# A change to a kernel

A Trainium2 kernel in raw Bass. Each change is traced through the code before it is run; then its result is given, and at the end why.

## The inputs

From the reference program:

~~~python
kernel_name = 'mk_flamingo_gated_d1_seqx_r8_e16fd3'
~~~

The reference program's inputs, by name, type and shape:

~~~text
x: float32 [32, 64, 128]
ctx_1024: float32 [32, 64, 128]
g_xattn: float32 [1]
g_ffn: float32 [1]
L0_xattn_w_q: float32 [128, 128]
L0_xattn_w_k: float32 [128, 128]
L0_xattn_w_v: float32 [128, 128]
L0_xattn_w_o: float32 [128, 128]
L0_ffn_Wr: float32 [128, 8]
L0_ffn_Wg: float32 [8, 128, 64]
L0_ffn_Wu: float32 [8, 128, 64]
L0_ffn_Wd: float32 [8, 64, 128]
L0_ffn_Sg: float32 [128, 128]
L0_ffn_Su: float32 [128, 128]
L0_ffn_Sd: float32 [128, 128]
L0_ffn_expert_bias: float32 [8]
~~~

## The kernel

This version passes the check below.

~~~python
from contextlib import ExitStack
import concourse.bass as bass
from concourse import mybir
F32 = mybir.dt.float32
F32R = mybir.dt.float32r
U32 = mybir.dt.uint32
ALU = mybir.AluOpType
ACT = mybir.ActivationFunctionType
AX = mybir.AxisListType
P = 128
SEQ = 64
SEQS = P // SEQ
HEADS, HD = 16, 8
PAIRS = HEADS // 2
QUADS = 4
SCALE = HD ** -0.5
EPS = 1e-5
EXPERTS, FE, FS = 8, 64, 128
F0 = 6 * FE
F1 = 2 * FE + FS
FALL = F0 + F1
CHUNKS = FALL // P
FILL = {(0, -1): 4, (0, 0): 4, (1, 0): 4, (0, 1): 0, (1, 1): 2, (3, 2): 9, (2, 3): 2}
C_ID, C_MASK, C_IOTA, C_ONES, C_END = 0, 128, 132, 140, 204
A_Q, A_K, A_V, A_O, A_END = 0, 128, 256, 384, 512
E_G0, E_U0, E_R = 0, F0, 2 * F0
E_G1 = E_R + EXPERTS
E_U1 = E_G1 + F1
E_D = E_U1 + F1
E_END = E_D + CHUNKS * P
def block_kernel(nc, x, ctxT, gates, consts, w_attn, w_ffn, expert_bias, out):
    n_tiles = x.shape[0] // P
    x_tiles = x.rearrange("(t p) d -> p t d", p=P)
    out_tiles = out.rearrange("(t p) d -> t p d", p=P)
    last = n_tiles - 1
    with ExitStack() as stack:
        def sbuf(name, shape, dt=F32):
            return stack.enter_context(nc.sbuf_tensor(name, shape, dt))
        def sem(name):
            return stack.enter_context(nc.semaphore(name))
        cst = sbuf("cst", [P, C_END])
        wa = sbuf("wa", [P, A_END])
        we = sbuf("we", [P, E_END])
        we_hi = sbuf("we_hi", [P, E_D], F32R)
        we_lo = sbuf("we_lo", [P, E_D], F32R)
        bias = sbuf("bias", [P, EXPERTS])
        g_in = sbuf("g_in", [P, 2])
        g_tanh = sbuf("g_tanh", [P, 2])
        zeros = sbuf("zeros", [P, P])
        pows = sbuf("pows", [P, 3])
        ident = cst[:, C_ID:C_ID + P]
        head_mask = cst[:, C_MASK:C_MASK + 4]
        iota = cst[:, C_IOTA:C_IOTA + EXPERTS]
        x_all = sbuf("x_all", [P, n_tiles, P])
        ctx = sbuf("ctx", [P, 2, P])
        st1 = sbuf("st1", [P, 6])
        mv1 = sbuf("mv1", [P, 2])
        ve1 = sbuf("ve1", [P, 1])
        rstd1 = sbuf("rstd1", [P, 1])
        xln = sbuf("xln", [P, 2, P])
        xlnT = sbuf("xlnT", [P, P])
        qT = sbuf("qT", [P, 2, P])
        kT = sbuf("kT", [P, P])
        km = sbuf("km", [P, 2, SEQS, 4, SEQ])
        vx = sbuf("vx", [P, 2, SEQS * QUADS, 2, 48])
        row_max = sbuf("row_max", [P, HEADS])
        probs = sbuf("probs", [P, 2, HEADS, SEQ])
        pT = sbuf("pT", [P, PAIRS, P])
        rden = sbuf("rden", [P, P])
        oT = sbuf("oT", [P, P])
        st2 = sbuf("st2", [P, 6])
        mv2 = sbuf("mv2", [P, 2])
        ve2 = sbuf("ve2", [P, 1])
        rstd2 = sbuf("rstd2", [P, 1])
        x2ln = sbuf("x2ln", [P, P])
        x2h = sbuf("x2h", [P, P], F32R)
        x2l = sbuf("x2l", [P, P], F32R)
        logits = sbuf("logits", [P, EXPERTS])
        top = sbuf("top", [P, 8])
        top_at = sbuf("top_at", [P, 8], U32)
        top_atf = sbuf("top_atf", [P, 8])
        e21 = sbuf("e21", [P, 1])
        den2 = sbuf("den2", [P, 1])
        half_p = sbuf("half_p", [P, 2])
        pick = sbuf("pick", [P, 2, EXPERTS])
        rw = sbuf("rw", [P, EXPERTS + FS // FE])
        th = sbuf("th", [P, FALL])
        sg = sbuf("sg", [P, FALL])
        hu = sbuf("hu", [P, FALL])
        hw = sbuf("hw", [P, FALL])
        hT = sbuf("hT", [P, CHUNKS, P])
        def bank(name):
            return stack.enter_context(nc.psum_tensor(name, [P, 512], F32))
        ps_s = stack.enter_context(nc.psum_tensor("ps_s", [P, HEADS, SEQ], F32))
        ps_t = [bank("ps_t0"), bank("ps_t1")]
        ps_g, ps_u, ps_qkv, ps_o = bank("ps_g"), bank("ps_u"), bank("ps_qkv"), bank("ps_o")
        Q, K, V, Y2 = (ps_qkv[:, P * i:P * (i + 1)] for i in range(4))
        O, X2T, Y1 = (ps_o[:, P * i:P * (i + 1)] for i in range(3))
        XT = ps_t[0][:, 3 * P:4 * P]
        D = ps_t[1][:, 0:P]
        consts_in, attn_in, ffn_in, small_in = sem("consts_in"), sem("attn_in"), sem("ffn_in"), sem("small_in")
        x_in = [sem("x_in0"), sem("x_in1"), sem("x_in2")]
        ctx_in = [sem("ctx_in0"), sem("ctx_in1")]
        stored = sem("stored")
        zeros_set = sem("zeros_set")
        we_hi_ready, we_lo_ready = sem("we_hi_ready"), sem("we_lo_ready")
        pows_ready, vx_zeroed, rw_half, gates_ready = sem("pows_ready"), sem("vx_zeroed"), sem("rw_half"), sem("gates_ready")
        st1_done, mv1_ready, rstd1_ready, ve1_done, xln_ready = sem("st1_done"), sem("mv1_ready"), sem("rstd1_ready"), sem("ve1_done"), sem("xln_ready")
        xT_ready, xlnT_ready, qkv_ready = sem("xT_ready"), sem("xlnT_ready"), sem("qkv_ready")
        kT_ready, vx_ready, km_ready = sem("kT_ready"), sem("vx_ready"), sem("km_ready")
        s_half_done, scores_ready = sem("s_half_done"), sem("scores_ready")
        max_done = [sem("max_done0"), sem("max_done1")]
        shifted = [sem("shifted0"), sem("shifted1")]
        probs_ready = [sem("probs_ready0"), sem("probs_ready1")]
        pT_ready = [sem("pT_ready0"), sem("pT_ready1")]
        pT_copied = [sem("pT_copied0"), sem("pT_copied1")]
        den_ready, rden_done, pv_ready, oT_ready, y1_ready = sem("den_ready"), sem("rden_done"), sem("pv_ready"), sem("oT_ready"), sem("y1_ready")
        x1_done, st2_done, mv2_ready, ve2_done, rstd2_ready = sem("x1_done"), sem("st2_done"), sem("mv2_ready"), sem("ve2_done"), sem("rstd2_ready")
        x2ln_ready, x2T_ready, x2h_ready, x2l_ready = sem("x2ln_ready"), sem("x2T_ready"), sem("x2h_ready"), sem("x2l_ready")
        g_ready = [sem("g_ready0"), sem("g_ready1")]
        u_ready = [sem("u_ready0"), sem("u_ready1")]
        th_ready = [sem("th_ready0"), sem("th_ready1")]
        sg_done = [sem("sg_done0"), sem("sg_done1")]
        hu_ready = [sem("hu_ready0"), sem("hu_ready1")]
        hw_ready = [sem("hw_ready0"), sem("hw_ready1")]
        logits_done, top_done, top_ready, e21_ready = sem("logits_done"), sem("top_done"), sem("top_ready"), sem("e21_ready")
        den2_done, p1_done, p2_done = sem("den2_done"), sem("p1_done"), sem("p2_done")
        picked, rw_done = sem("picked"), sem("rw_done")
        hT_ready = [sem("hT_ready0"), sem("hT_ready1")]
        hT_copied = [sem("hT_copied0"), sem("hT_copied1")]
        y2_ready, out_ready = sem("y2_ready"), sem("out_ready")
        block = stack.enter_context(nc.Block())
        def wait(eng, semaphore, value):
            if isinstance(value, int) and value <= 0:
                return
            eng.wait_ge(semaphore, value)
        def wait_apart(eng, semaphore, value, settled):
            if not isinstance(value, int):
                eng.wait_ge(settled, 1)
            wait(eng, semaphore, value)
        def run_steps(eng, step, ending_step=None):
            for s in range(-2, 4):
                step(s, s)
            with eng.Fori(4, last - 2, 2) as s:
                step(s, 4)
                step(s + 1, 5)
            for s in range(last - 1, last + 1):
                step(s, s)
            for s in range(last + 1, last + 5):
                (ending_step or step)(s, s)
        def exists(t):
            return 0 <= t <= last
        def tile_of(array, t):
            return array[:, bass.ds(t, 1), :].rearrange("p o d -> p (o d)")
        part = [slice(0, F0), slice(F0, FALL)]
        g_cols = [slice(E_G0, E_G0 + F0), slice(E_G1, E_G1 + F1)]
        u_cols = [slice(E_U0, E_U0 + F0 + EXPERTS), slice(E_U1, E_U1 + F1)]
        width = [F0, F1]
        chunks = [range(F0 // P), range(F0 // P, CHUNKS)]
        s_banks = [ps_s[:, 8 * c:8 * c + 8, :].rearrange("p h k -> p (h k)") for c in range(2)]
        def gu_banks(f, k):
            return s_banks if f == 1 and k == last else (ps_g, ps_u)
        def probs_bank(c, k):
            return s_banks[c] if k == last else ps_t[c][:]
        def den_bank(k):
            return s_banks[0][:, 0:P] if k == last else D
        def v_window(slot, b, pair):
            c = pair % 2
            return vx[:, slot, QUADS * b + pair // 2, :, :].rearrange("p c w -> p (c w)")[:, 32 * c:32 * c + 32]
        loads = [slice(0, 2), slice(2, 4), slice(4, n_tiles)]
        def weigh(eng, t, k, f):
            if f == 0 or k == last:
                wait(eng, rw_done, t + 1)
            wait(eng, hu_ready[f], t + 1)
            e0, e1 = part[f].start // FE, part[f].stop // FE
            eng.tensor_tensor(hw[:, part[f]].rearrange("p (e f) -> p e f", f=FE),
                              hu[:, part[f]].rearrange("p (e f) -> p e f", f=FE),
                              rw[:, e0:e1].rearrange("p (e o) -> p e o", o=1).broadcast_to([P, e1 - e0, FE]),
                              ALU.mult).then_inc(hw_ready[f], 1)
        @block.sync
        def _(sp):
            def load_x(i):
                sp.dma_start(x_all[:, loads[i], :], x_tiles[:, loads[i], :]).then_inc(x_in[i], 16)
            def load_context(t, k):
                if k >= 2:
                    wait(sp, qkv_ready, t - 1)
                sp.dma_start(ctx[:, k % 2, :], ctxT[:, bass.ds(t * P, P)]).then_inc(ctx_in[k % 2], 16)
            def store(t, k):
                wait(sp, out_ready, t + 1)
                sp.dma_start(out_tiles[bass.ds(t, 1), :, :].rearrange("o p d -> p (o d)"), tile_of(x_all, t)).then_inc(stored, 16)
            load_x(0)
            sp.dma_start(wa[:], w_attn).then_inc(attn_in, 16)
            def step(s, k):
                if exists(k + 2):
                    load_context(s + 2, k + 2)
                if k == -1:
                    load_x(1)
                    load_x(2)
                if exists(k - 4):
                    store(s - 4, k - 4)
            run_steps(sp, step)
            sp.wait_ge(stored, 16 * n_tiles)
        @block.scalar
        def _(act):
            act.dma_start(cst[:], consts).then_inc(consts_in, 16)
            act.dma_start(g_in[:], gates.partition_broadcast(P)).then_inc(small_in, 16)
            act.dma_start(bias[:], expert_bias.partition_broadcast(P)).then_inc(small_in, 16)
            act.dma_start(we[:], w_ffn).then_inc(ffn_in, 16)
            act.wait_ge(small_in, 32)
            act.activation(g_tanh[:], g_in[:], ACT.Tanh).then_inc(gates_ready, 1)
            act.wait_ge(vx_zeroed, 1)
            def copy_norm(t, k):
                wait(act, xT_ready, t + 1)
                act.copy(xlnT[:], XT).then_inc(xlnT_ready, 1)
            def copy_queries_and_keys(t, k):
                wait(act, qkv_ready, t + 1)
                act.copy(qT[:, k % 2, :], Q)
                act.copy(kT[:], K).then_inc(kT_ready, 1)
            def copy_values(t, k):
                if k >= 2:
                    wait(act, pv_ready, t - 1)
                for h2 in range(2):
                    rows = slice(SEQ * h2, SEQ * (h2 + 1))
                    v_copy = act.copy(vx[rows, k % 2, :, :, HD * h2:HD * (h2 + 1)],
                                      V[rows, :].rearrange("p (bg c d) -> p bg c d", c=2, d=HD))
                v_copy.then_inc(vx_ready, 1)
            def exponentials(t, k, c):
                wait(act, shifted[c], t + 1)
                half = probs[:, k % 2, 8 * c:8 * c + 8, :]
                act.activation(half, half, ACT.Exp, scale=SCALE).then_inc(probs_ready[c], 1)
            def copy_probs(t, k, c):
                wait(act, pT_ready[c], t + 1)
                act.copy(pT[:, 4 * c:4 * c + 4, :], probs_bank(c, k).rearrange("p (c t) -> p c t", t=P)).then_inc(pT_copied[c], 1)
            def copy_second_norm(t, k):
                wait(act, x2T_ready, t + 1)
                act.copy(x2h[:], X2T).then_inc(x2h_ready, 1)
            def tanh(t, k, f):
                wait(act, g_ready[f], t + 1)
                act.activation(th[:, part[f]], gu_banks(f, k)[0][:, 0:width[f]], ACT.Tanh, scale=0.5).then_inc(th_ready[f], 1)
            def top_ratio(t, k):
                wait(act, top_ready, t + 1)
                act.activation(e21[:], top[:, 0:1], ACT.Exp, bias=top[:, 1:2], scale=-1.0).then_inc(e21_ready, 1)
            def copy_products(t, k, f):
                wait(act, hT_ready[f], t + 1)
                act.copy(hT[:, chunks[f][0]:chunks[f][-1] + 1, :],
                         ps_t[f][:, 0:len(chunks[f]) * P].rearrange("p (c t) -> p c t", t=P)).then_inc(hT_copied[f], 1)
            def step(s, k):
                if exists(k - 3):
                    copy_products(s - 3, k - 3, 0)
                if exists(k - 2):
                    copy_second_norm(s - 2, k - 2)
                if exists(k - 3):
                    copy_products(s - 3, k - 3, 1)
                if exists(k - 1) and k <= last:
                    copy_probs(s - 1, k - 1, 0)
                if exists(k + 1):
                    copy_queries_and_keys(s + 1, k + 1)
                if exists(k - 1) and k <= last:
                    copy_probs(s - 1, k - 1, 1)
                if exists(k - 2):
                    tanh(s - 2, k - 2, 0)
                    top_ratio(s - 2, k - 2)
                if exists(k + 1):
                    copy_values(s + 1, k + 1)
                if exists(k + 2):
                    copy_norm(s + 2, k + 2)
                if exists(k):
                    exponentials(s, k, 0)
                    exponentials(s, k, 1)
                if exists(k - 2):
                    tanh(s - 2, k - 2, 1)
                if k == last:
                    copy_probs(k, k, 0)
                    copy_probs(k, k, 1)
            run_steps(act, step)
        @block.gpsimd
        def _(pool):
            pool.memset(pows[:, 0:1], -0.5)
            pool.memset(pows[:, 2:3], EPS)
            pool.memset(pows[:, 1:2], -1.0).then_inc(pows_ready, 1)
            pool.memset(rw[:], 0.5).then_inc(rw_half, 1)
            pool.wait_ge(pows_ready, 1)
            pool.wait_ge(rw_half, 1)
            pool.wait_ge(consts_in, 16)
            def inverse_root(t, mv, ve, rstd, mv_ready, ve_done, rstd_ready):
                wait(pool, mv_ready, t + 1)
                pool.tensor_tensor(ve[:], mv[:, 1:2], pows[:, 2:3], ALU.add).then_inc(ve_done, 1)
                wait(pool, ve_done, t + 1)
                pool.tensor_tensor(rstd[:], ve[:], pows[:, 0:1], ALU.pow).then_inc(rstd_ready, 1)
            def masked_keys(t, k):
                wait(pool, kT_ready, t + 1)
                keys = kT[:].rearrange("p (b o k) -> p b o k", b=SEQS, o=1).broadcast_to([P, SEQS, 4, SEQ])
                mask = head_mask.rearrange("p (o j u) -> p o j u", o=1, u=1).broadcast_to([P, SEQS, 4, SEQ])
                pool.tensor_tensor(km[:, k % 2, :, :, :], keys, mask, ALU.mult).then_inc(km_ready, 1)
            def router_weights(t, k):
                wait_apart(pool, e21_ready, t + 1, pows_ready)
                pool.tensor_scalar(den2[:], e21[:], 2.0, 2.0, ALU.mult, ALU.add).then_inc(den2_done, 1)
                wait(pool, den2_done, t + 1)
                pool.tensor_tensor(half_p[:, 0:1], den2[:], pows[:, 1:2], ALU.pow).then_inc(p1_done, 1)
                wait_apart(pool, top_ready, t + 1, pows_ready)
                pool.tensor_copy(top_atf[:], top_at[:])
                wait(pool, p1_done, t + 1)
                pool.tensor_tensor(half_p[:, 1:2], e21[:], half_p[:, 0:1], ALU.mult).then_inc(p2_done, 1)
                wait_apart(pool, p2_done, t + 1, pows_ready)
                for i in range(2):
                    pick_i = pool.tensor_scalar(pick[:, i, :], iota, top_atf[:, i:i + 1], half_p[:, i:i + 1],
                                                ALU.is_equal, ALU.mult)
                pick_i.then_inc(picked, 1)
                wait(pool, picked, t + 1)
                pool.tensor_tensor(rw[:, 0:EXPERTS], pick[:, 0, :], pick[:, 1, :], ALU.add).then_inc(rw_done, 1)
            def step(s, k):
                if exists(k - 2):
                    inverse_root(s - 2, mv2, ve2, rstd2, mv2_ready, ve2_done, rstd2_ready)
                if exists(k - 3) and k - 3 < last:
                    weigh(pool, s - 3, k - 3, 1)
                if exists(k + 2):
                    inverse_root(s + 2, mv1, ve1, rstd1, mv1_ready, ve1_done, rstd1_ready)
                if exists(k + 1):
                    masked_keys(s + 1, k + 1)
                if exists(k - 2):
                    router_weights(s - 2, k - 2)
                    weigh(pool, s - 2, k - 2, 0)
            run_steps(pool, step)
        @block.vector
        def _(dve):
            dve.memset(zeros[:], 0.0).then_inc(zeros_set, 1)
            dve.memset(vx[:], 0.0).then_inc(vx_zeroed, 1)
            def split_weights():
                dve.wait_ge(ffn_in, 16)
                dve.tensor_copy(we_hi[:], we[:, 0:E_D]).then_inc(we_hi_ready, 1)
                dve.wait_ge(we_hi_ready, 1)
                dve.tensor_tensor(we_lo[:], we[:, 0:E_D], we_hi[:].bitcast(F32), ALU.subtract).then_inc(we_lo_ready, 1)
            def first_stats(t, k):
                for i, tiles in enumerate(loads):
                    if k == tiles.start:
                        dve.wait_ge(x_in[i], 16)
                dve.bn_stats(st1[:], tile_of(x_all, t)).then_inc(st1_done, 1)
            def first_mean(t, k):
                if not exists(k - 4):
                    dve.wait_ge(st1_done, k + 1)
                dve.bn_aggr(mv1[:], st1[:]).then_inc(mv1_ready, 1)
            def first_norm(t, k):
                wait(dve, rstd1_ready, t + 1)
                dve.tensor_scalar(xln[:, k % 2, :], tile_of(x_all, t), mv1[:, 0:1], rstd1[:, 0:1], ALU.subtract, ALU.mult) \
                   .then_inc(xln_ready, 1)
            def maximum(t, k, c):
                if c == 0:
                    wait(dve, scores_ready, t + 1)
                heads = slice(8 * c, 8 * c + 8)
                dve.tensor_reduce(row_max[:, heads], ps_s[:, heads, :], AX.X, ALU.max).then_inc(max_done[c], 1)
            def shift(t, k, c):
                wait(dve, max_done[c], t + 1)
                heads = slice(8 * c, 8 * c + 8)
                dve.tensor_tensor(probs[:, k % 2, heads, :], ps_s[:, heads, :],
                                  row_max[:, heads].rearrange("p (h o) -> p h o", o=1).broadcast_to([P, 8, SEQ]),
                                  ALU.subtract).then_inc(shifted[c], 1)
            def inverse_denominators(t, k):
                wait(dve, den_ready, t + 1)
                dve.reciprocal(rden[:], den_bank(k)).then_inc(rden_done, 1)
            def attention_output(t, k):
                wait(dve, pv_ready, t + 1)
                wait(dve, rden_done, t + 1)
                dve.tensor_tensor(oT[:], O, rden[:], ALU.mult).then_inc(oT_ready, 1)
            def first_residual(t, k):
                if k == 0:
                    dve.wait_ge(gates_ready, 1)
                wait(dve, y1_ready, t + 1)
                dve.scalar_tensor_tensor(tile_of(x_all, t), Y1, g_tanh[:, 0:1], tile_of(x_all, t),
                                         ALU.mult, ALU.add).then_inc(x1_done, 1)
            def second_stats(t, k):
                wait_apart(dve, x1_done, t + 1, gates_ready)
                dve.bn_stats(st2[:], tile_of(x_all, t)).then_inc(st2_done, 1)
            def second_mean(t, k):
                wait_apart(dve, st2_done, t + 1, gates_ready)
                dve.bn_aggr(mv2[:], st2[:]).then_inc(mv2_ready, 1)
            def second_norm(t, k):
                wait(dve, rstd2_ready, t + 1)
                dve.tensor_scalar(x2ln[:], tile_of(x_all, t), mv2[:, 0:1], rstd2[:, 0:1], ALU.subtract, ALU.mult) \
                   .then_inc(x2ln_ready, 1)
            def second_norm_rest(t, k):
                wait(dve, x2h_ready, t + 1)
                dve.tensor_tensor(x2l[:], X2T, x2h[:].bitcast(F32), ALU.subtract).then_inc(x2l_ready, 1)
            def router_top(t, k):
                if k == 0:
                    dve.wait_ge(small_in, 32)
                wait(dve, u_ready[0], t + 1)
                dve.tensor_tensor(logits[:], ps_u[:, F0:F0 + EXPERTS], bias[:], ALU.add).then_inc(logits_done, 1)
                wait_apart(dve, logits_done, t + 1, gates_ready)
                dve.max(top[:], logits[:]).then_inc(top_done, 1)
            def router_index(t, k):
                wait_apart(dve, top_done, t + 1, gates_ready)
                dve.max_index(top_at[:], top[:], logits[:]).then_inc(top_ready, 1)
            def gated(t, k, f):
                wait(dve, th_ready[f], t + 1)
                dve.scalar_tensor_tensor(sg[:, part[f]], th[:, part[f]], 1.0, gu_banks(f, k)[0][:, 0:width[f]],
                                         ALU.add, ALU.mult).then_inc(sg_done[f], 1)
            def gated_up(t, k, f):
                if f == 1:
                    wait(dve, u_ready[f], t + 1)
                wait(dve, sg_done[f], t + 1)
                dve.tensor_tensor(hu[:, part[f]], sg[:, part[f]], gu_banks(f, k)[1][:, 0:width[f]], ALU.mult) \
                   .then_inc(hu_ready[f], 1)
            def second_residual(t, k):
                wait(dve, y2_ready, t + 1)
                dve.scalar_tensor_tensor(tile_of(x_all, t), Y2, g_tanh[:, 1:2], tile_of(x_all, t),
                                         ALU.mult, ALU.add).then_inc(out_ready, 1)
            def step(s, k):
                if exists(k + 2):
                    first_stats(s + 2, k + 2)
                if exists(k - 2):
                    first_residual(s - 2, k - 2)
                    second_stats(s - 2, k - 2)
                if exists(k - 3):
                    gated(s - 3, k - 3, 1)
                if exists(k - 2):
                    second_mean(s - 2, k - 2)
                if exists(k - 3):
                    gated_up(s - 3, k - 3, 1)
                    if k - 3 == last:
                        weigh(dve, s - 3, k - 3, 1)
                if exists(k - 2):
                    second_norm(s - 2, k - 2)
                if exists(k - 4):
                    second_residual(s - 4, k - 4)
                if exists(k + 2):
                    first_mean(s + 2, k + 2)
                if exists(k):
                    maximum(s, k, 0)
                if exists(k - 2):
                    second_norm_rest(s - 2, k - 2)
                if exists(k):
                    maximum(s, k, 1)
                    shift(s, k, 0)
                if k - 1 == last:
                    inverse_denominators(s - 1, k - 1)
                    attention_output(s - 1, k - 1)
                if exists(k - 2):
                    router_top(s - 2, k - 2)
                if exists(k):
                    shift(s, k, 1)
                if exists(k - 2):
                    router_index(s - 2, k - 2)
                if exists(k + 2):
                    first_norm(s + 2, k + 2)
                if exists(k - 1) and k <= last:
                    inverse_denominators(s - 1, k - 1)
                    attention_output(s - 1, k - 1)
                if exists(k - 2):
                    gated(s - 2, k - 2, 0)
                    gated_up(s - 2, k - 2, 0)
                if k == -1:
                    split_weights()
            run_steps(dve, step)
        @block.tensor
        def _(pe):
            def keep_warm(count, bank):
                for _ in range(count):
                    pe.matmul(bank[:, 0:P], zeros[:], zeros[:], start=True, stop=True)
            def norm_transposed(t, k):
                if k == 0:
                    pe.wait_ge(consts_in, 16)
                wait(pe, xln_ready, t + 1)
                pe.transpose(XT, xln[:, k % 2, :], ident).then_inc(xT_ready, 1)
            def projections(t, k):
                if k == 0:
                    pe.wait_ge(attn_in, 16)
                wait(pe, ctx_in[k % 2], (t - (k % 2)) * 8 + 16)
                if exists(k - 5):
                    wait(pe, out_ready, t - 4)
                else:
                    wait(pe, vx_ready, t)
                wait(pe, xlnT_ready, t + 1)
                pe.matmul(K, wa[:, A_K:A_K + P], ctx[:, k % 2, :], start=True, stop=True)
                pe.matmul(Q, wa[:, A_Q:A_Q + P], xlnT[:], start=True, stop=True)
                for b in range(SEQS):
                    for h2 in range(2):
                        mm = pe.matmul(V[SEQ * h2:SEQ * (h2 + 1), SEQ * b:SEQ * (b + 1)],
                                       ctx[:, k % 2, SEQ * b:SEQ * (b + 1)], wa[:, A_V + SEQ * h2:A_V + SEQ * (h2 + 1)],
                                       start=True, stop=True, tile_position=(0, SEQ * h2))
                mm.then_inc(qkv_ready, 1)
            def scores(t, k, half):
                if half == 0:
                    if k == last:
                        wait(pe, shifted[1], t)
                    wait(pe, km_ready, t + 1)
                else:
                    wait(pe, s_half_done, t + 1)
                for b in range(SEQS):
                    for quad in (half, half + 2):
                        rows = slice(32 * quad, 32 * quad + 32)
                        cols = slice(SEQ * b, SEQ * (b + 1))
                        mm = pe.matmul(ps_s[cols, 4 * quad:4 * quad + 4, :], qT[rows, k % 2, cols], km[rows, k % 2, b, :, :],
                                       start=True, stop=True, tile_position=(32 * quad, SEQ * b))
                mm.then_inc(scores_ready if half else s_half_done, 1)
            def probs_transposed(t, k, c):
                if c == 0 and not exists(k - 2):
                    wait(pe, xlnT_ready, min(t + 3, n_tiles))
                if exists(k - 2) and k < last:
                    wait(pe, hT_copied[c], t - 1)
                wait(pe, probs_ready[c], t + 1)
                for i in range(4):
                    h = 8 * c + 2 * i
                    mm = pe.transpose(probs_bank(c, k)[:, P * i:P * (i + 1)],
                                      probs[:, k % 2, h:h + 2, :].rearrange("p h k -> p (h k)"), ident)
                mm.then_inc(pT_ready[c], 1)
            def denominators(t, k):
                wait(pe, pT_copied[0], t + 1)
                wait(pe, pT_copied[1], t + 1)
                for c in range(2):
                    for quad in range(QUADS):
                        mm = pe.matmul(den_bank(k)[32 * quad:32 * quad + 32, :], cst[:, C_ONES + 32 * c:C_ONES + 32 * (c + 1)],
                                       pT[:, 2 * quad + c, :], start=(c == 0), stop=(c == 1), tile_position=(0, 32 * quad))
                mm.then_inc(den_ready, 1)
            def weighted_values(t, k):
                if k < 4:
                    wait(pe, vx_ready, t + 1)
                if k == last:
                    wait(pe, x2l_ready, t)
                for b in range(SEQS):
                    cols = slice(SEQ * b, SEQ * (b + 1))
                    for c in range(2):
                        for quad in range(QUADS):
                            pair = 2 * quad + c
                            mm = pe.matmul(O[32 * quad:32 * quad + 32, cols], v_window(k % 2, b, pair), pT[:, pair, cols],
                                           start=(c == 0), stop=(c == 1), tile_position=(0, 32 * quad))
                mm.then_inc(pv_ready, 1)
            def output_projection(t, k):
                wait(pe, oT_ready, t + 1)
                pe.matmul(Y1, oT[:], wa[:, A_O:A_O + P], start=True, stop=True).then_inc(y1_ready, 1)
            def second_norm_transposed(t, k):
                wait(pe, x2ln_ready, t + 1)
                pe.transpose(X2T, x2ln[:], ident).then_inc(x2T_ready, 1)
            def three_passes(ps, cols, ready):
                out_cols = ps[:, 0:cols.stop - cols.start]
                pe.matmul(out_cols, x2h[:], we_lo[:, cols], start=True, stop=False)
                pe.matmul(out_cols, x2h[:], we_hi[:, cols], start=False, stop=False)
                pe.matmul(out_cols, x2l[:], we_hi[:, cols], start=False, stop=True).then_inc(ready, 1)
            def gate(t, k, f):
                if f == 1 and k < last:
                    wait(pe, sg_done[0], t + 1)
                three_passes(gu_banks(f, k)[0], g_cols[f], g_ready[f])
            def up(t, k, f):
                if f == 0:
                    if k == 0:
                        pe.wait_ge(we_lo_ready, 1)
                    wait(pe, x2l_ready, t + 1)
                elif k < last:
                    wait(pe, hu_ready[0], t + 1)
                three_passes(gu_banks(f, k)[1], u_cols[f], u_ready[f])
            def products_transposed(t, k, f):
                if f == 0 and k + 4 <= last:
                    wait(pe, xlnT_ready, t + 5)
                wait(pe, hw_ready[f], t + 1)
                for i, c in enumerate(chunks[f]):
                    mm = pe.transpose(ps_t[f][:, P * i:P * (i + 1)], hw[:, P * c:P * (c + 1)], ident)
                mm.then_inc(hT_ready[f], 1)
            def down(t, k, f):
                if f == 0:
                    if exists(k + 4):
                        wait(pe, vx_ready, t + 5)
                    elif exists(k - 1):
                        wait(pe, out_ready, t)
                wait(pe, hT_copied[f], t + 1)
                for c in chunks[f]:
                    mm = pe.matmul(Y2, hT[:, c, :], we[:, E_D + P * c:E_D + P * (c + 1)],
                                   start=(c == 0), stop=(c == CHUNKS - 1))
                if f == 1:
                    mm.then_inc(y2_ready, 1)
            pe.wait_ge(zeros_set, 1)
            keep_warm(9, ps_u)
            def step(s, k):
                if exists(k):
                    scores(s, k, 1)
                if exists(k - 1):
                    probs_transposed(s - 1, k - 1, 0)
                if exists(k - 2):
                    second_norm_transposed(s - 2, k - 2)
                if exists(k - 3):
                    products_transposed(s - 3, k - 3, 1)
                if exists(k + 1):
                    projections(s + 1, k + 1)
                keep_warm(FILL.get((0, k), 0), ps_g)
                if exists(k - 1):
                    probs_transposed(s - 1, k - 1, 1)
                keep_warm(FILL.get((1, k), 0), ps_g)
                if exists(k - 2):
                    up(s - 2, k - 2, 0)
                    gate(s - 2, k - 2, 0)
                if exists(k - 1):
                    denominators(s - 1, k - 1)
                    weighted_values(s - 1, k - 1)
                if exists(k + 2):
                    norm_transposed(s + 2, k + 2)
                if exists(k + 1):
                    scores(s + 1, k + 1, 0)
                if exists(k - 3):
                    down(s - 3, k - 3, 0)
                if exists(k - 1):
                    output_projection(s - 1, k - 1)
                if exists(k - 2):
                    gate(s - 2, k - 2, 1)
                if exists(k - 3):
                    down(s - 3, k - 3, 1)
                if exists(k - 2):
                    up(s - 2, k - 2, 1)
                if k == last:
                    probs_transposed(k, k, 0)
                    probs_transposed(k, k, 1)
                if exists(k - 2):
                    products_transposed(s - 2, k - 2, 0)
            def ending_step(s, k):
                if exists(k - 2):
                    second_norm_transposed(s - 2, k - 2)
                if exists(k - 3):
                    products_transposed(s - 3, k - 3, 1)
                if exists(k - 1):
                    denominators(s - 1, k - 1)
                if exists(k - 3):
                    keep_warm(FILL.get((2, k - last), 0), ps_g)
                    down(s - 3, k - 3, 0)
                if exists(k - 1):
                    weighted_values(s - 1, k - 1)
                if exists(k - 2):
                    up(s - 2, k - 2, 0)
                    gate(s - 2, k - 2, 0)
                if exists(k - 3):
                    down(s - 3, k - 3, 1)
                if exists(k - 1):
                    output_projection(s - 1, k - 1)
                if exists(k - 2):
                    gate(s - 2, k - 2, 1)
                    up(s - 2, k - 2, 1)
                    keep_warm(FILL.get((3, k - last), 0), ps_t[0])
                    products_transposed(s - 2, k - 2, 0)
            run_steps(pe, step, ending_step)
def kernel(x, ctx_1024, g_xattn, g_ffn, L0_xattn_w_q, L0_xattn_w_k, L0_xattn_w_v, L0_xattn_w_o, L0_ffn_Wr,
           L0_ffn_Wg, L0_ffn_Wu, L0_ffn_Wd, L0_ffn_Sg, L0_ffn_Su, L0_ffn_Sd, L0_ffn_expert_bias):
    import numpy as np
    import concourse.bacc as bacc
    from concourse.bass_utils import run_bass_kernel_spmd
    shape = x.shape
    rows = shape[0] * shape[1]
    consts = np.zeros((P, C_END), np.float32)
    r = np.arange(P)
    consts[r, C_ID + r] = 1
    consts[r, C_MASK + r % 32 // HD] = 1
    consts[:, C_IOTA:C_IOTA + EXPERTS] = np.arange(EXPERTS)
    for c in range(2):
        for d in range(HD):
            consts[r, C_ONES + 32 * c + 16 * c + HD * (r // SEQ) + d] = 1
    wv = np.asarray(L0_xattn_w_v).reshape(PAIRS, 2, HD, P).transpose(1, 0, 2, 3).reshape(P, P)
    w_attn = np.concatenate([np.asarray(L0_xattn_w_q).T, np.asarray(L0_xattn_w_k).T, wv.T, np.asarray(L0_xattn_w_o).T], axis=1)
    def features(w, shared):
        return np.concatenate([np.asarray(w).transpose(1, 0, 2).reshape(P, EXPERTS * FE), np.asarray(shared)], axis=1)
    wg, wu = features(L0_ffn_Wg, L0_ffn_Sg), features(L0_ffn_Wu, L0_ffn_Su)
    wd = np.concatenate([np.asarray(L0_ffn_Wd).reshape(EXPERTS * FE, P), np.asarray(L0_ffn_Sd)], axis=0)
    wd = wd.reshape(CHUNKS, P, P).transpose(1, 0, 2).reshape(P, CHUNKS * P)
    w_ffn = np.concatenate([wg[:, :F0], wu[:, :F0], np.asarray(L0_ffn_Wr), wg[:, F0:], wu[:, F0:], wd], axis=1)
    arrays = {
        "x": np.asarray(x).reshape(rows, P),
        "ctxT": np.asarray(ctx_1024).reshape(rows, P).T,
        "gates": np.concatenate([np.asarray(g_xattn), np.asarray(g_ffn)]),
        "consts": consts,
        "w_attn": w_attn,
        "w_ffn": w_ffn,
        "expert_bias": np.asarray(L0_ffn_expert_bias),
    }
    arrays = {k: np.ascontiguousarray(v) for k, v in arrays.items()}
    nc = bacc.Bacc("TRN2", target_bir_lowering=False, num_devices=1)
    args = [nc.dram_tensor(k, v.shape, mybir.dt.from_np(v.dtype), kind="ExternalInput").ap() for k, v in arrays.items()]
    out = nc.dram_tensor("out", (rows, P), F32, kind="ExternalOutput").ap()
    block_kernel(nc, *args, out)
    got = run_bass_kernel_spmd(nc, [arrays], core_ids=[0])
    return got.results[0]["out"].reshape(shape)
~~~

## The check

Each version is built for the chip and then run in the instruction-level simulator with its race detector on. The run must end, and the outputs must be finite and agree with the reference within bounds. A version can fail by a data race, a semaphore race, a deadlock, NaN or inf, wrong values, a read of memory that it has not written, or a refusal by the build. The simulator fills memory that was never written with NaN and refuses most reads of bytes that still belong to an earlier tile. The race detector takes semaphore waits and drains, with what follows from them, as order. Queue order serves between TensorE's matmuls and transposes, except in the row-tile case below; on another engine it does not order a compute instruction's write after an earlier compute instruction's read, whatever the distance. It also counts as data races, when nothing orders them, two engines on one PSUM bank and 32-partition quadrant, reads included; two matmuls from different row tiles of one tiling mode into one bank and quadrant; and two Pool instructions in which different Q7 cores both read or both write the same 16 partitions, the cores being counted from each operand's start partition. A wait on an engine's compute instruction covers its earlier compute instructions. Most reads of SBUF or PSUM bytes last written under another tensor's name are refused, padding included.

## Change 1, to the kernel above

~~~diff
--- before.py
+++ after.py
@@ -20,7 +20,7 @@
 F1 = 2 * FE + FS
 FALL = F0 + F1
 CHUNKS = FALL // P
-FILL = {(0, -1): 4, (0, 0): 4, (1, 0): 4, (0, 1): 0, (1, 1): 2, (3, 2): 9, (2, 3): 2}
+FILL = {(0, -1): 4, (0, 0): 4, (1, 0): 4, (0, 1): 0, (1, 1): 2, 3: 5, 2: 2}
 C_ID, C_MASK, C_IOTA, C_ONES, C_END = 0, 128, 132, 140, 204
 A_Q, A_K, A_V, A_O, A_END = 0, 128, 256, 384, 512
 E_G0, E_U0, E_R = 0, F0, 2 * F0
@@ -138,7 +138,7 @@
             if not isinstance(value, int):
                 eng.wait_ge(settled, 1)
             wait(eng, semaphore, value)
-        def run_steps(eng, step, ending_step=None):
+        def run_steps(eng, step, ending):
             for s in range(-2, 4):
                 step(s, s)
             with eng.Fori(4, last - 2, 2) as s:
@@ -146,8 +146,7 @@
                 step(s + 1, 5)
             for s in range(last - 1, last + 1):
                 step(s, s)
-            for s in range(last + 1, last + 5):
-                (ending_step or step)(s, s)
+            ending()
         def exists(t):
             return 0 <= t <= last
         def tile_of(array, t):
@@ -169,7 +168,7 @@
             return vx[:, slot, QUADS * b + pair // 2, :, :].rearrange("p c w -> p (c w)")[:, 32 * c:32 * c + 32]
         loads = [slice(0, 2), slice(2, 4), slice(4, n_tiles)]
         def weigh(eng, t, k, f):
-            if f == 0 or k == last:
+            if f == 0 or k >= last - 1:
                 wait(eng, rw_done, t + 1)
             wait(eng, hu_ready[f], t + 1)
             e0, e1 = part[f].start // FE, part[f].stop // FE
@@ -198,7 +197,10 @@
                     load_x(2)
                 if exists(k - 4):
                     store(s - 4, k - 4)
-            run_steps(sp, step)
+            def ending():
+                for t in range(last - 3, last + 1):
+                    store(t, t)
+            run_steps(sp, step, ending)
             sp.wait_ge(stored, 16 * n_tiles)
         @block.scalar
         def _(act):
@@ -251,11 +253,11 @@
                     copy_second_norm(s - 2, k - 2)
                 if exists(k - 3):
                     copy_products(s - 3, k - 3, 1)
-                if exists(k - 1) and k <= last:
+                if exists(k - 1):
                     copy_probs(s - 1, k - 1, 0)
                 if exists(k + 1):
                     copy_queries_and_keys(s + 1, k + 1)
-                if exists(k - 1) and k <= last:
+                if exists(k - 1):
                     copy_probs(s - 1, k - 1, 1)
                 if exists(k - 2):
                     tanh(s - 2, k - 2, 0)
@@ -272,7 +274,22 @@
                 if k == last:
                     copy_probs(k, k, 0)
                     copy_probs(k, k, 1)
-            run_steps(act, step)
+            def ending():
+                t = last - 1
+                copy_products(t - 1, t - 1, 0)
+                copy_second_norm(t, t)
+                copy_products(t - 1, t - 1, 1)
+                tanh(t, t, 0)
+                top_ratio(t, t)
+                tanh(t, t, 1)
+                copy_second_norm(last, last)
+                tanh(last, last, 0)
+                top_ratio(last, last)
+                tanh(last, last, 1)
+                for t in (last - 1, last):
+                    copy_products(t, t, 0)
+                    copy_products(t, t, 1)
+            run_steps(act, step, ending)
         @block.gpsimd
         def _(pool):
             pool.memset(pows[:, 0:1], -0.5)
@@ -306,12 +323,14 @@
                     pick_i = pool.tensor_scalar(pick[:, i, :], iota, top_atf[:, i:i + 1], half_p[:, i:i + 1],
                                                 ALU.is_equal, ALU.mult)
                 pick_i.then_inc(picked, 1)
+                if k == last:
+                    wait(pool, hw_ready[1], t)
                 wait(pool, picked, t + 1)
                 pool.tensor_tensor(rw[:, 0:EXPERTS], pick[:, 0, :], pick[:, 1, :], ALU.add).then_inc(rw_done, 1)
             def step(s, k):
                 if exists(k - 2):
                     inverse_root(s - 2, mv2, ve2, rstd2, mv2_ready, ve2_done, rstd2_ready)
-                if exists(k - 3) and k - 3 < last:
+                if exists(k - 3):
                     weigh(pool, s - 3, k - 3, 1)
                 if exists(k + 2):
                     inverse_root(s + 2, mv1, ve1, rstd1, mv1_ready, ve1_done, rstd1_ready)
@@ -320,7 +339,16 @@
                 if exists(k - 2):
                     router_weights(s - 2, k - 2)
                     weigh(pool, s - 2, k - 2, 0)
-            run_steps(pool, step)
+            def ending():
+                t = last - 1
+                inverse_root(t, mv2, ve2, rstd2, mv2_ready, ve2_done, rstd2_ready)
+                weigh(pool, t - 1, t - 1, 1)
+                inverse_root(last, mv2, ve2, rstd2, mv2_ready, ve2_done, rstd2_ready)
+                router_weights(t, t)
+                weigh(pool, t, t, 0)
+                router_weights(last, last)
+                weigh(pool, last, last, 0)
+            run_steps(pool, step, ending)
         @block.vector
         def _(dve):
             dve.memset(zeros[:], 0.0).then_inc(zeros_set, 1)
@@ -416,8 +444,6 @@
                     second_mean(s - 2, k - 2)
                 if exists(k - 3):
                     gated_up(s - 3, k - 3, 1)
-                    if k - 3 == last:
-                        weigh(dve, s - 3, k - 3, 1)
                 if exists(k - 2):
                     second_norm(s - 2, k - 2)
                 if exists(k - 4):
@@ -431,9 +457,6 @@
                 if exists(k):
                     maximum(s, k, 1)
                     shift(s, k, 0)
-                if k - 1 == last:
-                    inverse_denominators(s - 1, k - 1)
-                    attention_output(s - 1, k - 1)
                 if exists(k - 2):
                     router_top(s - 2, k - 2)
                 if exists(k):
@@ -442,7 +465,7 @@
                     router_index(s - 2, k - 2)
                 if exists(k + 2):
                     first_norm(s + 2, k + 2)
-                if exists(k - 1) and k <= last:
+                if exists(k - 1):
                     inverse_denominators(s - 1, k - 1)
                     attention_output(s - 1, k - 1)
                 if exists(k - 2):
@@ -450,7 +473,40 @@
                     gated_up(s - 2, k - 2, 0)
                 if k == -1:
                     split_weights()
-            run_steps(dve, step)
+            def ending():
+                t = last - 1
+                first_residual(t, t)
+                second_stats(t, t)
+                gated(t - 1, t - 1, 1)
+                second_mean(t, t)
+                gated_up(t - 1, t - 1, 1)
+                second_norm(t, t)
+                second_residual(t - 2, t - 2)
+                second_norm_rest(t, t)
+                inverse_denominators(last, last)
+                attention_output(last, last)
+                router_top(t, t)
+                router_index(t, t)
+                first_residual(last, last)
+                second_stats(last, last)
+                gated(t, t, 0)
+                second_mean(last, last)
+                gated_up(t, t, 0)
+                gated(t, t, 1)
+                second_norm(last, last)
+                gated_up(t, t, 1)
+                second_residual(t - 1, t - 1)
+                second_norm_rest(last, last)
+                router_top(last, last)
+                weigh(dve, t, t, 1)
+                router_index(last, last)
+                for f in range(2):
+                    gated(last, last, f)
+                    gated_up(last, last, f)
+                weigh(dve, last, last, 1)
+                second_residual(t, t)
+                second_residual(last, last)
+            run_steps(dve, step, ending)
         @block.tensor
         def _(pe):
             def keep_warm(count, bank):
@@ -543,6 +599,8 @@
                 if f == 0:
                     if k == 0:
                         pe.wait_ge(we_lo_ready, 1)
+                    if k == last:
+                        wait(pe, hu_ready[1], t)
                     wait(pe, x2l_ready, t + 1)
                 elif k < last:
                     wait(pe, hu_ready[0], t + 1)
@@ -608,31 +666,35 @@
                     probs_transposed(k, k, 1)
                 if exists(k - 2):
                     products_transposed(s - 2, k - 2, 0)
-            def ending_step(s, k):
-                if exists(k - 2):
-                    second_norm_transposed(s - 2, k - 2)
-                if exists(k - 3):
-                    products_transposed(s - 3, k - 3, 1)
-                if exists(k - 1):
-                    denominators(s - 1, k - 1)
-                if exists(k - 3):
-                    keep_warm(FILL.get((2, k - last), 0), ps_g)
-                    down(s - 3, k - 3, 0)
-                if exists(k - 1):
-                    weighted_values(s - 1, k - 1)
-                if exists(k - 2):
-                    up(s - 2, k - 2, 0)
-                    gate(s - 2, k - 2, 0)
-                if exists(k - 3):
-                    down(s - 3, k - 3, 1)
-                if exists(k - 1):
-                    output_projection(s - 1, k - 1)
-                if exists(k - 2):
-                    gate(s - 2, k - 2, 1)
-                    up(s - 2, k - 2, 1)
-                    keep_warm(FILL.get((3, k - last), 0), ps_t[0])
-                    products_transposed(s - 2, k - 2, 0)
-            run_steps(pe, step, ending_step)
+            def ending():
+                t = last - 1
+                second_norm_transposed(t, t)
+                products_transposed(t - 1, t - 1, 1)
+                denominators(last, last)
+                down(t - 1, t - 1, 0)
+                weighted_values(last, last)
+                up(t, t, 0)
+                gate(t, t, 0)
+                down(t - 1, t - 1, 1)
+                output_projection(last, last)
+                gate(t, t, 1)
+                up(t, t, 1)
+                second_norm_transposed(last, last)
+                up(last, last, 0)
+                gate(last, last, 0)
+                gate(last, last, 1)
+                up(last, last, 1)
+                for f in range(2):
+                    products_transposed(t, t, f)
+                for f in range(2):
+                    down(t, t, f)
+                keep_warm(FILL[3], ps_t[0])
+                for f in range(2):
+                    products_transposed(last, last, f)
+                keep_warm(FILL[2], ps_g)
+                for f in range(2):
+                    down(last, last, f)
+            run_steps(pe, step, ending)
 def kernel(x, ctx_1024, g_xattn, g_ffn, L0_xattn_w_q, L0_xattn_w_k, L0_xattn_w_v, L0_xattn_w_o, L0_ffn_Wr,
            L0_ffn_Wg, L0_ffn_Wu, L0_ffn_Wd, L0_ffn_Sg, L0_ffn_Su, L0_ffn_Sd, L0_ffn_expert_bias):
     import numpy as np
~~~

### Trace

1. The hunks in order.
 - `FILL` gains the int keys 3 and 2 and loses two tuple keys.
 - `run_steps` takes `ending` and calls it once in place of four tail steps.
 - `weigh` waits for `rw_done` when `k >= last - 1`.
 - SP's ending does the four last stores.
 - ACT's ending lists its copies, tanh and `top_ratio`.
 - Pool adds `wait(pool, hw_ready[1], t)` before the `rw` write at `k == last`, and gets an ending.
 - DVE gets an ending that weighs part 1 of tiles `last - 1` and `last`.
 - PE's `up` waits for `hu_ready[1]` at `k == last`. PE's ending places `up`/`gate` of `last` before `products_transposed(t, t, f)`, with `t = last - 1`.
 The buffers concerned are `hw`, `hu`, `rw`, `hT`, `ps_g`, `ps_u`, `ps_s`, `ps_t`, `ps_o` and `ps_qkv`.

2. Python and shapes. All five engines pass `ending`, and it takes no argument. The remaining `FILL.get((0, k), 0)` and `FILL.get((1, k), 0)` keep their tuple keys, and `FILL[3]`, `FILL[2]` exist. No operand is new in shape or engine. In the loop k is 4 or 5, so the new `k == last` and `k >= last - 1` tests never fire for its tiles k-3 and k-2. The dropped `k <= last` conditions were always true inside steps up to `last`. Nothing here refuses the build.

3. Take last = 7, t = 6 for numbers. Can the queues deadlock?
 - Pool's `inverse_root(last, ...)` sits before `router_weights(t, t)` and needs `mv2_ready >= 8`.
 - DVE reaches `second_mean(last, last)` after `gated(t, t, 0)`, which needs `th_ready[0] >= 7`, from ACT's `tanh(t, t, 0)`, from PE's `gate(t, t, 0)`. None of these needs tile 6's router weights.
 - `weigh(dve, t, t, 1)` needs `rw_done >= 7`, which Pool gives after `inverse_root(last)`.
 - Pool's `rw` write for 7 waits `hw_ready[1] >= 7`, from that DVE weigh.
 - `down(last, last, 0)` waits `out_ready >= 7`, from `second_residual(t, t)`, after `down(t, t, 1)`.
 The chain runs to the end.

4. Is `ps_g`/`ps_u` safe when `up(last, last, 0)` writes? `wait(pe, hu_ready[1], t)` asks for 7, the increment of `gated_up(t, t, 1)`. That instruction is after `router_top(t)`, `gated(t, t, 1)` and all DVE reads of both banks. ACT's tanh reads precede through `th_ready`. This closes.

5. Are the `ps_s` banks free for `gate(last, last, 1)`? They last held probabilities and denominators of tile 7. `output_projection(last, last)` waits `oT_ready >= 8`, after `rden_done`, and `denominators` waited both `pT_copied`. This closes too. In `ps_o`, `weighted_values(last)` waits `x2l_ready >= 7`, and X2T of 7 waits `x2ln_ready >= 8`, past the read of Y1.

6. Router buffers. `top_at` of 7 is written by `router_index(last, last)`; the Pool reader of tile 6 finished before `rw_done = 7`, which DVE's `weigh(dve, t, t, 1)` awaited just before. `e21` of 7 is written by ACT after `top_ready >= 8`, so after the same point. `rw` of 7 follows the DVE reader by the new wait, and Pool's own reader `weigh(pool, t, t, 0)` by the wait on `den2_done`, an increment of a later Pool instruction. All closed.

7. `hw` has one slot, `sbuf("hw", [P, FALL])`. Part 0 of tile 6 is written by `weigh(pool, t, t, 0)` and read by PE's `products_transposed(t, t, 0)`. The next writer is `weigh(pool, last, last, 0)`. Does that writer wait for the transposes?
 - Its waits are `rw_done >= 8` (Pool's own) and `hu_ready[0] >= 8`.
 - `hu_ready[0] = 8` comes from DVE's `gated_up(last, last, 0)`, behind `gated(last, last, 0)`, behind `th_ready[0] >= 8`, behind ACT's `tanh(last, last, 0)`, behind `g_ready[0] >= 8`, incremented by PE's `gate(last, last, 0)`.
 - PE's list places that before `products_transposed(t, t, f)`: `up(last, last, 0)`, `gate(last, last, 0)`, `gate(last, last, 1)`, `up(last, last, 1)`, then the transposes of tile 6. The increment therefore covers matmuls before the transposes, not the transposes.
 - The route through `e21_ready` is `top_ready`, `u_ready[0]`, PE's `up(last, last, 0)`: earlier still. The route through `hw_ready[1] >= 7` is DVE's weigh of tile 6, also with no later PE increment.
 - ACT's `copy_products(t, t, 0)`, which would carry `hT_ready[0] >= 7`, stands after `tanh(last, last, 1)` and after `top_ratio(last, last)`, so nothing awaited here includes it.
 PE's read of `hw[:, 0:384]` of tile 6 and Pool's write for tile 7 are unordered.

8. Part 1 likewise? `weigh(dve, last, last, 1)` waits `rw_done >= 8` and `hu_ready[1] >= 8`; the latest PE increment behind it is `u_ready[1] = 8` from `up(last, last, 1)`, again before `products_transposed(t, t, 1)`. DVE's `second_residual(t, t)`, which would wait `y2_ready`, stands after the weigh. Unordered as well.

9. `hu` part 0: Pool reads tile 6 in `weigh(pool, t, t, 0)`, after its `rw_done = 7`. DVE overwrites it in `gated_up(last, last, 0)`. DVE's last Pool wait is `rw_done >= 7`, whose increment precedes that read; the read's own increment `hw_ready[0]` is awaited only by PE, in `products_transposed(t, t, 0)`, after the PE increments that DVE sees. A third unordered pair. The Trainium skill's overview describes engines as independent processors that synchronize only through semaphores, so listing order across queues closes none of these.

10. `hT`: copies of tile 7 wait `hT_ready[f] >= 8`, given after `down(t, t, f)` in PE's queue, so they follow those reads. `keep_warm(FILL[3], ps_t[0])` follows `down(t, t, 0)`'s `hT_copied[0] >= 7`, and `keep_warm(FILL[2], ps_g)` follows `hw_ready[1] >= 8`, past the last reads of `ps_g`. Sound.

11. Weighing: the build and the queues go through, but moving tile 7's gate and up passes ahead of tile 6's product transposes removes the order that kept single-slot `hw` safe and, together with Pool's `inverse_root(last, ...)` now ahead of `weigh(pool, t, t, 0)`, the order that kept `hu` safe. Three write-after-read pairs have no semaphore path, independent of timing, so the race detector should report them. Wrong values would be only a schedule-dependent consequence. A data race is the forecast.

Verdict before the run: it fails with a data race (chance of passing: 4 in 100).

### Result

The version failed with a data race.

~~~text
RaceCondition: Single-core race (core 0)
WRITE(hu) without proper synchronization with prior op READ(hu) which is Pool instruction #223, but this WRITE is only synchronized with Pool instructions through #222.
Prior Instruction I-619 :  PL TensorTensor wait:S[hu_ready0]>=15 out=[dt.float32@hw_set:[[640, 128], [1, 384]]] in=[dt.float32@hu_set:[[640, 128], [1, 384]], dt.float32@rw_set:[[10, 128], [1, 6], [0, 64]]] op=AluOpType.mult  update:S[hw_ready0]++1
Current Instruction I-1058 : DVE TensorTensor wait:S[sg_done0]>=16 out=[dt.float32@hu_set:[[640, 128], [1, 384]]] in=[dt.float32@sg_set:[[640, 128], [1, 384]], dt.float32@ps_u_set:[[512, 128], [1, 384]]] op=AluOpType.mult  update:S[hu_ready0]++1
~~~

## Trying a fix

Step 9 found it. I-619, Pool #223, waiting `hu_ready0` >= 15, is `weigh(pool, t, t, 0)`; I-1058, waiting `sg_done0` >= 16, is `gated_up(last, last, 0)`. A DVE wait on `hT_ready[f]` covers `hw_ready[0]` too, and mends steps 7 and 8.

~~~diff
--- before.py
+++ after.py
@@ -503,4 +503,5 @@
                 for f in range(2):
                     gated(last, last, f)
+                    wait(dve, hT_ready[f], last)
                     gated_up(last, last, f)
                 weigh(dve, last, last, 1)
~~~

With part 0, DVE waits for PE's transposes of tile `t`, which had awaited Pool's read of `hu`; Pool's next `hw` write follows through `hu_ready[0]`. Part 1 covers `weigh(dve, last, last, 1)`. No cycle arises: those transposes need `weigh(dve, t, t, 1)` and Pool's weigh, both ahead of the waits. The next `hT_ready` increments depend on DVE's later work, so the counts are safe. What remains is a hidden pair elsewhere in the rewritten endings. Chance of passing: 88 in 100.

The patched version passed the check.

The run confirms that `wait(dve, hT_ready[f], last)` leaves no reported race and no deadlock; the patched version was not run on a chip. It cures the fault and mends steps 7 and 8 as well, though neither part of the wait was tested alone. Each `gated_up` of `last` now stands behind PE's transposes, where `hu` part 0 needed only Pool's weigh and `hu` part 1 needed no further wait, so that overlap is given up.

## Why change 1 failed

In the kernel before the change, PE transposed both parts of tile `last - 1` before `up` of `last`, so the PE increments that DVE and Pool awaited carried the order. The new ending places `up` and `gate` of `last` first.

The rule is that a write has to be ordered, through semaphores, after another engine's last read of the same bytes; here no such path exists. The Trainium skill's overview calls unsynced concurrent access to the same memory a real hazard, so on a chip Pool could read tile `last`'s values from `hu` while weighing tile `last - 1`; whether the two overlap there was not tested.

The trace in hindsight. Step 9 decided it: it named the reported pair and the `rw_done` wait as DVE's last knowledge of Pool. Its numbers rest on the assumed `last = 7` of step 3; the message shows 15, with the same order.

Steps 7 and 8 named further races, on `hw` parts 0 and 1. The printed waits support both; the failing run stopped at `hu`, so no message names them. The patched version orders both with its `hT_ready[f]` wait.

The result of the failing version does not test step 3's deadlock trace. The patched version ran to the end with the same engine lists and two more waits on DVE, one for each `f`.

To carry over. When a kernel's tail is reordered so that one tile's producer passes run ahead of the previous tile's consumers, list each single-slot buffer and recheck which awaited increment comes after its last read: an increment that used to carry that order may now be issued before it.
